# A change to a kernel

A Trainium2 kernel in raw Bass. Each change is traced through the code before it is run; then its result is given, and at the end why.

## The inputs

The reference program's inputs, by name, type and shape:

~~~text
x: float32 [8, 100, 512]
ctx_2048: float32 [8, 361, 512]
g_xattn: float32 [1]
g_ffn: float32 [1]
L0_xattn_Wq: float32 [512, 512]
L0_xattn_bq: float32 [512]
L0_xattn_Wkv: float32 [512, 1024]
L0_xattn_bkv: float32 [1024]
L0_xattn_Wp: float32 [512, 512]
L0_xattn_bp: float32 [512]
L0_ffn_Wg: float32 [16, 512]
L0_ffn_W1: float32 [16, 352, 512]
L0_ffn_W3: float32 [16, 352, 512]
L0_ffn_W2: float32 [16, 512, 352]
L0_ffn_Ws1: float32 [704, 512]
L0_ffn_Ws3: float32 [704, 512]
L0_ffn_Ws2: float32 [512, 704]
~~~

## The kernel

This version passes the check below. Parts that the changes do not touch are left out, as marked.

~~~python
import math
from contextlib import ExitStack
import concourse.bass as bass
from concourse import mybir
def gated_xattn_moe_kernel(
    nc: bass.Bass,
    x: bass.AP,
    ctx_t: bass.AP,
    g_xattn: bass.AP,
    g_ffn: bass.AP,
    wq: bass.AP,
    bq: bass.AP,
    wkv: bass.AP,
    bkv: bass.AP,
    wp: bass.AP,
    bp: bass.AP,
    wg_t: bass.AP,
    w_up: bass.AP,
    w_down: bass.AP,
    out: bass.AP,
):
    f32, bf16, i16 = mybir.dt.float32, mybir.dt.bfloat16, mybir.dt.int16
    ALU, ACT, AX = mybir.AluOpType, mybir.ActivationFunctionType, mybir.AxisListType
    P = 128
    NTOK, D = x.shape
    DC = D // P
    NKEY = ctx_t.shape[2]
    H, HD = 16, 32
    HG = P // HD
    NG = H // HG
    T = (NTOK + P - 1) // P
    TAIL = NTOK - (T - 1) * P
    KT = (NKEY + P - 1) // P
    KPAD = KT * P
    E = wg_t.shape[2]
    EX = w_up.shape[0]
    INTER = w_up.shape[2] // (2 * DC)
    IC = w_down.shape[2] // D
    IW = [min(P, INTER - P * c) for c in range(IC)]
    EG, TOPG, TOPK = 4, 2, 4
    LN_EPS = 1e-5
    QSCALE = 1.0 / math.sqrt(HD)
    LOG255 = math.log(255.0)
    BANK = 512
    BANK_SPANS = lambda banks: [(a * BANK, min(b * BANK, NKEY) - a * BANK) for a, b in zip(banks, banks[1:])]
    MAX_SPANS, MAX_BANK = BANK_SPANS([0, 2, 3, 5, 6]), [0, 2]
    EXP_SPANS, EXP_BANK = BANK_SPANS([0, 2, 4, 6]), [3, 5]
    NM, NE, OUT_BANK = len(MAX_SPANS), len(EXP_SPANS), 7
    ctx = ExitStack()
    with ctx:
        def sb(name, shape, dt):
            return ctx.enter_context(nc.sbuf_tensor(name, shape, dt))
        def sem(name):
            return ctx.enter_context(nc.semaphore(name))
        key_parts = nc.dram_tensor("key_parts", [KPAD, H * P], bf16, kind="Internal").ap()
        arena_a = sb("arena_a", [P, DC * KPAD], f32)
        arena_b = sb("arena_b", [P, 4608], f32)
        x_sb = sb("x_sb", [P, T, D], f32)
        w_qkv = sb("w_qkv", [P, 3, DC, D], f32)
        bias_rows = sb("bias_rows", [P, 3, D], f32)
        bv_col = sb("bv_col", [P, NG], f32)
        xt = sb("xt", [P, T * D], f32)
        q_t = sb("q_t", [P, H, T * P], bf16)
        v_q = sb("v_q", [P, KT, D], bf16)
# ... lines 65 to 67 left out
        proj_r = sb("proj_r", [P, 2, D], f32)
        parts = sb("parts", [P, 2, H, HG, HD], bf16)
        ident = sb("ident", [P, P], f32)
        gates = sb("gates", [P, 2], f32)
# ... lines 72 to 89 left out
        score = sb("score", [P, T, E], f32)
        tok = sb("tok", [P, T], f32)
        grp = sb("grp", [P, T, EG], f32)
        grp_rank = sb("grp_rank", [P, T, EG], f32)
        rank = sb("rank", [P, T, E], f32)
        weight = sb("weight", [P, T, EX], f32)
        before = sb("before", [P, E, E], f32)
        before_g = sb("before_g", [P, EG, EG], f32)
        ps = ctx.enter_context(nc.psum_tensor("ps", [P, 8, BANK], f32))
        ps_flat = ps[:, :, :].rearrange("p b n -> p (b n)")
        ctx_sb = arena_a[:, :].rearrange("p (k n) -> p k n", k=DC)
        def bf_view(a, cols):
            return arena_a[:, a:a + cols // 2].bitcast(bf16)
# ... lines 103 to 105 left out
        p_bf = [bf_view(half * (4 + i), KPAD) for i in range(2)]
        p_t = [bf_view(half * (6 + i), KPAD).rearrange("p (c q) -> p c q", q=P) for i in range(2)]
        UPC, DNC = 2 * DC * INTER, IC * D
        up_sb = [arena_a[:, i * (UPC + DNC):i * (UPC + DNC) + UPC].rearrange("p (w k n) -> p w k n", w=2, k=DC)
                 for i in range(2)]
        down_sb = [arena_a[:, i * (UPC + DNC) + UPC:(i + 1) * (UPC + DNC)].rearrange("p (c n) -> p c n", c=IC)
                   for i in range(2)]
        xn = arena_b[:, 0:T * D].rearrange("p (t d) -> p t d", t=T)
        v_f = arena_b[:, 0:KPAD]
        v_i = arena_b[:, KPAD:KPAD + half].bitcast(i16)
# ... lines 116 to 120 left out
        x2_t = q_f32[:, DC * T * P:2 * DC * T * P].rearrange("p (k q) -> p k q", k=DC)
        y_sb = v_q[:, :, :].rearrange("p c d -> p (c d)").bitcast(f32)[:, 0:T * D].rearrange("p (t d) -> p t d", t=T)
        wp_sb = w_qkv[:, 0, :, :]
        h_act = proj_f
        h_mul = proj_d
        h_t = proj_r
        rank_tmp = arena_b[:, 0:T * E * E].rearrange("p (t e f) -> p t e f", t=T, e=E)
        rank_eq = arena_b[:, T * E * E:2 * T * E * E].rearrange("p (t e f) -> p t e f", t=T, e=E)
        s_x, s_wq, s_wk, s_wv, s_wp, s_small = map(sem, ["x_in", "wq_in", "wk_in", "wv_in", "wp_in", "small_in"])
        s_ctx = sem("ctx_in")
        s_pad = sem("pads_zeroed")
# ... lines 132 to 135 left out
        s_tr = sem("transposes_done")
# ... lines 137 to 142 left out
        s_mid = sem("middle_part_ready")
        s_parts = sem("low_part_ready")
# ... lines 145 to 161 left out
        s_av = sem("head_output_done")
# ... lines 163 to 169 left out
        s_lg = sem("logits_done")
        s_lgc = sem("logits_centred")
        s_sc = sem("score_exps_done")
        s_w = sem("routing_weights_ready")
        s_up_in = [sem("up_weights_in_0"), sem("up_weights_in_1")]
        s_dn_in = [sem("down_weights_in_0"), sem("down_weights_in_1")]
        s_h = sem("up_products_done")
        s_silu = sem("silu_done")
        s_hm = sem("hidden_ready")
        s_htr = sem("hidden_transposes_done")
        s_ht = sem("hidden_transposed_copied")
        s_y = sem("down_product_done")
        s_ya = sem("expert_added")
        s_store = sem("output_ready")
        s_done = sem("output_stored")
        s_dve = sem("dve_chain")
        s_act = sem("act_chain")
        s_pool = sem("pool_chain")
        s_sp = sem("sp_waits_passed")
        NP = T + KT
        def spread(a, shape):
            return a.unsqueeze(2).to_broadcast(shape)
        NTILE = H * T
        UN = 2 * T
        BODIES = NTILE // UN
        EB = EX // 2
        block = ctx.enter_context(nc.Block())
        @block.sync
        def _(sp):
            sp.wait_ge(s_pad, 1)
            sp.dma_start(x_sb[:, 0:T - 1, :], x[0:(T - 1) * P, :].rearrange("(t p) d -> p t d", p=P)).then_inc(s_x, 16)
            sp.dma_start(x_sb[0:TAIL, T - 1, :], x[(T - 1) * P:NTOK, :]).then_inc(s_x, 16)
            sp.dma_start(w_qkv[:, 0, :, :], wq.rearrange("(k p) n -> p k n", p=P)).then_inc(s_wq, 16)
            sp.dma_start(bias_rows[:, 0, :], bq.unsqueeze(0).to_broadcast([P, D])).then_inc(s_small, 16)
            sp.dma_start(bias_rows[:, 1, :], bkv[0:D].unsqueeze(0).to_broadcast([P, D])).then_inc(s_small, 16)
            sp.dma_start(bias_rows[:, 2, :], bp.unsqueeze(0).to_broadcast([P, D])).then_inc(s_small, 16)
            sp.dma_start(gates[:, 0:1], g_xattn.unsqueeze(0).to_broadcast([P, 1])).then_inc(s_small, 16)
# ... lines 207 to 229 left out
            def wait_tile(sem_, value):
                sp.wait_ge(sem_, value)
                sp.sem_inc(s_sp, 1)
# ... lines 233 to 235 left out
            def transpose_p(n, k):
                wait_tile(s_conv, n - 1)
                if not isinstance(n, int) or n >= 4:
                    wait_tile(s_av, n - 3)
                sp.dma_start_transpose(p_t[k % 2], p_bf[k % 2]).then_inc(s_pt[k % 2], 16)
            def tiles(i, first, last):
                for k in range(UN):
                    n = i * UN + k
                    if not first or k >= 2:
                        transpose_p(n, k)
                    if k == 2:
                        if not first:
                            wait_tile(s_qb, NE * (i * UN))
                        load_keys(i * 2 + 1, 1)
                    if k == T + 2 and not last:
                        wait_tile(s_qb, NE * (i * UN + T))
                        load_keys(i * 2 + 2, 0)
# ... lines 253 to 258 left out
            tiles(BODIES - 1, False, True)
            for k in range(2):
                transpose_p(NTILE + k, k)
            def load_expert(e, slot):
                sp.dma_start(arena_a[:, slot * (UPC + DNC):slot * (UPC + DNC) + UPC].unsqueeze(1),
                             w_up[bass.ds(e, 1)].rearrange("e p n -> p e n")).then_inc(s_up_in[slot], 16)
                sp.dma_start(arena_a[:, slot * (UPC + DNC) + UPC:(slot + 1) * (UPC + DNC)].unsqueeze(1),
                             w_down[bass.ds(e, 1)].rearrange("e p n -> p e n")).then_inc(s_dn_in[slot], 16)
            sp.wait_ge(s_av, NTILE)
            load_expert(0, 0)
            load_expert(1, 1)
            with sp.Fori(1, EB) as b:
                for slot in range(2):
                    sp.wait_ge(s_y, (b * 2 + slot - 1) * T)
                    load_expert(b * 2 + slot, slot)
            for t in range(T):
                rows = P if t < T - 1 else TAIL
                sp.wait_ge(s_store, t + 1)
                sp.dma_start(out[t * P:t * P + rows, :], y_sb[0:rows, t, :]).then_inc(s_done, 16)
            sp.wait_ge(s_done, 16 * T)
        @block.tensor
        def _(pe):
            mm = nc.tensor.matmul
            def transpose_tokens(src, done, ready, wait_count, copied, base):
                for t in range(T):
                    pe.wait_ge(ready, wait_count(t))
# ... lines 285 to 307 left out
            NV = (NKEY + BANK - 1) // BANK
# ... lines 309 to 347 left out
            def before_tile(i, k, d):
                return (i, k - d) if k >= d else (i - 1, k - d + UN)
# ... lines 350 to 387 left out
            transpose_tokens(xn, s_tr, s_xn, lambda t: T + t + 1, s_xt, T)
            pe.wait_ge(s_xt, 2 * T)
            for t in range(T):
                for k in range(DC):
                    last = mm(ps[:, 4, t * E:(t + 1) * E], x2_t[:, k, t * P:(t + 1) * P], wg_sb[:, k, :],
                              start=(k == 0), stop=(k == DC - 1))
            last.then_inc(s_lg, 1)
            def up(b, slot, t, u):
                for w in range(2):
                    for k in range(DC):
                        last = mm(ps[:, 2 * (t % 2) + w, 0:INTER], x2_t[:, k, t * P:(t + 1) * P],
                                  up_sb[slot][:, w, k, :], start=(k == 0), stop=(k == DC - 1))
                last.then_inc(s_h, 1)
            def down(b, slot, t, u):
                pe.wait_ge(s_hm, u + 1)
                for c in range(IC):
                    last = nc.tensor.transpose(ps[0:IW[c], 4, c * P:(c + 1) * P],
                                               h_mul[:, u_par(t, slot), c * P:c * P + IW[c]], ident[:, :])
                last.then_inc(s_htr, 1)
                pe.wait_ge(s_ht, u + 1)
                for c in range(IC):
                    last = mm(ps[:, 6 + u_par(t, slot), :], h_t[0:IW[c], u_par(t, slot), c * P:(c + 1) * P],
                              down_sb[slot][0:IW[c], c, :], start=(c == 0), stop=(c == IC - 1))
                last.then_inc(s_y, 1)
            def u_par(t, slot):
                return (slot * T + t) % 2
            def experts(b, first):
                for slot in range(2):
                    pe.wait_ge(s_up_in[slot], 16 * (b + 1))
                    pe.wait_ge(s_dn_in[slot], 16 * (b + 1))
                    for t in range(T):
                        u = (b * 2 + slot) * T + t
                        if not (first and slot == 0 and t == 0):
                            pe.wait_ge(s_hm, u)
                        up(b, slot, t, u)
                        down(b, slot, t, u)
            pe.wait_ge(s_lgc, 1)
            experts(0, True)
            with pe.Fori(1, EB) as b:
                experts(b, False)
        @block.scalar
        def _(act):
            chain = [0]
            def link(ins):
                chain[0] += 1
                ins.then_inc(s_act, 1)
                act.wait_ge(s_act, chain[0])
            act.wait_ge(s_var, 1)
            nc.scalar.activation(std[:, :], std[:, :], ACT.Sqrt).then_inc(s_std, 1)
            def copy_transposed(done, count, copied, dst, scale=None):
                for t in range(T):
                    act.wait_ge(done, count + t + 1)
                    src = ps[:, t % 2, :].rearrange("p (k q) -> p k q", k=DC)
                    if scale is None:
                        last = nc.scalar.copy(dst[:, :, t * P:(t + 1) * P], src)
                    else:
                        for k in range(DC):
                            last = nc.scalar.activation(dst[:, k, t * P:(t + 1) * P], src[:, k, :], ACT.Copy,
                                                        scale=scale[:, k:k + 1])
                    last.then_inc(copied, 1)
# ... lines 448 to 461 left out
            NV = (NKEY + BANK - 1) // BANK
# ... lines 463 to 489 left out
            def tiles(i, first):
                for k in range(UN):
                    n = i * UN + k
                    exps(i, n, k)
                    if k >= 3:
                        keep_output(i, n - 3, k - 3)
                    elif not first:
                        keep_output(i - 1, n - 3, k - 3 + UN)
# ... lines 498 to 503 left out
            copy_transposed(s_otr, 0, s_ot, attn_t, v_step)
            act.wait_ge(s_var, 2)
            nc.scalar.activation(std[:, :], std[:, :], ACT.Sqrt).then_inc(s_std, 1)
            copy_transposed(s_tr, T, s_xt, x2_t)
            act.wait_ge(s_lgc, 1)
            nc.scalar.activation(score[:, :, :], logit[:, :, :], ACT.Exp).then_inc(s_sc, 1)
            def hidden(u, k):
                act.wait_ge(s_h, u + 1)
                nc.scalar.activation(h_act[:, k % 2, 0:INTER], ps[:, 2 * (k % T % 2), 0:INTER], ACT.Silu
                                     ).then_inc(s_silu, 1)
                act.wait_ge(s_htr, u + 1)
                for c in range(IC):
                    last = nc.scalar.copy(h_t[0:IW[c], k % 2, c * P:(c + 1) * P], ps[0:IW[c], 4, c * P:(c + 1) * P])
                last.then_inc(s_ht, 1)
            with act.Fori(0, EB) as b:
                for k in range(2 * T):
                    hidden(b * 2 * T + k, k)
        @block.vector
        def _(dve):
            v = nc.vector
            chain = [0]
            def link(ins):
                chain[0] += 1
                ins.then_inc(s_dve, 1)
                dve.wait_ge(s_dve, chain[0])
# ... lines 529 to 576 left out
            NV = (NKEY + BANK - 1) // BANK
# ... lines 578 to 611 left out
            def tiles(i, first, base):
                for k in range(UN):
                    n = i * UN + k
                    if k >= 2:
                        to_bf16(i, n, k - 2)
                    elif not first:
                        to_bf16(i - 1, n, k - 2 + UN)
                    maximum(i, n, k, base)
# ... lines 620 to 651 left out
            link(v.tensor_reduce(grp[:, :, :], score[:, :, :].rearrange("p t (g e) -> p t g e", g=EG), AX.X, ALU.max))
            def ranks(dst, a, n, mask, tmp, eq):
                shape = [P, T, n, n]
                other, own = a.unsqueeze(2).to_broadcast(shape), a.unsqueeze(3).to_broadcast(shape)
                v.tensor_tensor(tmp, other, own, ALU.is_gt)
                link(v.tensor_tensor(eq, other, own, ALU.is_equal))
                link(v.tensor_tensor(eq, eq, mask.unsqueeze(1).to_broadcast(shape), ALU.mult))
                link(v.tensor_tensor(tmp, tmp, eq, ALU.add))
                link(v.tensor_reduce(dst, tmp, AX.X, ALU.add))
            dve.wait_ge(s_tr, 2 * T)
            small = lambda a: arena_b[:, a:a + T * EG * EG].rearrange("p (t e f) -> p t e f", t=T, e=EG)
            dve.wait_ge(s_pool, 4)
            ranks(grp_rank[:, :, :], grp[:, :, :], EG, before_g[:, :, :], small(0), small(T * EG * EG))
            link(v.tensor_scalar(grp[:, :, :], grp_rank[:, :, :], TOPG - 0.5, None, ALU.is_lt))
            link(v.tensor_scalar(grp_rank[:, :, :], grp[:, :, :], -1.0, None, ALU.add))
            by_group = lambda a: a.rearrange("p t (g e) -> p t g e", g=EG)
# ... lines 668 to 670 left out
            link(v.tensor_tensor(by_group(logit[:, :, :]), by_group(logit[:, :, :]),
                                 grp_rank[:, :, :].unsqueeze(3).to_broadcast(gs), ALU.add))
            ranks(rank[:, :, :], logit[:, :, :], E, before[:, :, :], rank_tmp, rank_eq)
            link(v.tensor_scalar(rank[:, :, :], rank[:, :, :], TOPK - 0.5, None, ALU.is_lt))
            v.memset(weight[:, :, E:EX], 1.0)
            link(v.tensor_tensor(weight[:, :, 0:E], rank[:, :, :], score[:, :, :], ALU.mult))
            v.memset(y_sb[:, :, :], 0.0).then_inc(s_ya, 1)
            def expert_tile(b, k):
                slot, t = divmod(k, T)
                u = b * 2 * T + k
                dve.wait_ge(s_silu, u + 1)
                v.tensor_tensor(h_mul[:, k % 2, 0:INTER], ps[:, 2 * (t % 2) + 1, 0:INTER], h_act[:, k % 2, 0:INTER],
                                ALU.mult).then_inc(s_hm, 1)
                dve.wait_ge(s_y, u + 1)
                dve.wait_ge(s_ya, u + 1)
                v.scalar_tensor_tensor(y_sb[:, t, :], ps[:, 6 + k % 2, :], weight[:, t, bass.ds(b * 2 + slot, 1)],
                                       y_sb[:, t, :], ALU.mult, ALU.add).then_inc(s_ya, 1)
            with dve.Fori(0, EB) as b:
                for k in range(2 * T):
                    expert_tile(b, k)
            dve.wait_ge(s_ya, EX * T + 1)
            for t in range(T):
                v.scalar_tensor_tensor(y_sb[:, t, :], y_sb[:, t, :], gates[:, 1:2], x_sb[:, t, :],
                                       ALU.mult, ALU.add).then_inc(s_store, 1)
        @block.gpsimd
        def _(pool):
            p = nc.gpsimd
            p.memset(x_sb[:, T - 1, :], 0.0).then_inc(s_pad, 1)
            p.memset(ctx_sb[:, :, NKEY:KPAD], 0.0).then_inc(s_pool, 1)
            p.memset(ident[:, :], 0.0).then_inc(s_pool, 1)
            pool.wait_ge(s_pool, 2)
            p.affine_select(out=ident[:, :], in_=ident[:, :], compare_op=ALU.not_equal, fill=1.0, base=0,
                            pattern=[[-1, P]], channel_multiplier=1).then_inc(s_ident, 1)
            p.memset(before[:, :, :], 1.0).then_inc(s_pool, 1)
            pool.wait_ge(s_pool, 3)
            p.affine_select(out=before[:, :, :], in_=before[:, :, :], compare_op=ALU.is_gt, fill=0.0, base=0,
                            pattern=[[1, E], [-1, E]], channel_multiplier=0).then_inc(s_pool, 1)
            p.memset(before_g[:, :, :], 1.0).then_inc(s_ident, 1)
            pool.wait_ge(s_ident, 2)
            p.affine_select(out=before_g[:, :, :], in_=before_g[:, :, :], compare_op=ALU.is_gt, fill=0.0, base=0,
                            pattern=[[1, EG], [-1, EG]], channel_multiplier=0).then_inc(s_pool, 1)
            for kt in range(KT):
                j = T + kt
                b = j % 2
                heads = lambda a: a.rearrange("p (h d) -> p h d", h=H)
                pool.wait_ge(s_kd, kt + 1)
                pool.wait_ge(s_hi, kt + 1)
                p.tensor_tensor(heads(proj_r[:, b, :]), heads(proj_d[:, b, :]), parts[:, b, :, 0, :],
                                ALU.subtract).then_inc(s_rest, 1)
                pool.wait_ge(s_rest, kt + 1)
                pool.wait_ge(s_mid, kt + 1)
                p.tensor_tensor(parts[:, b, :, 2, :], heads(proj_r[:, b, :]), parts[:, b, :, 1, :],
                                ALU.subtract).then_inc(s_parts, 1)
def kernel(**inputs):
    import numpy as _np
    import concourse.bacc as _bacc
    from concourse import mybir as _mybir
    from concourse.bass_utils import run_bass_kernel_spmd as _run
    P = 128
    a = {k: _np.asarray(v) for k, v in inputs.items()}
    x, ctx = a["x"], a["ctx_2048"]
    D = x.shape[-1]
    DC = D // P
    w1, w3, w2 = a["L0_ffn_W1"], a["L0_ffn_W3"], a["L0_ffn_W2"]
    E, I = w1.shape[:2]
    s1 = a["L0_ffn_Ws1"].reshape(-1, I, D)
    s3 = a["L0_ffn_Ws3"].reshape(-1, I, D)
    s2 = a["L0_ffn_Ws2"].reshape(D, -1, I).transpose(1, 0, 2)
    IC = (I + P - 1) // P
    def up(w):
        return w.reshape(-1, I, DC, P).transpose(0, 3, 2, 1)
    def down(w):
        full = _np.zeros((w.shape[0], IC * P, D), w.dtype)
        full[:, :I] = w.transpose(0, 2, 1)
        return full.reshape(-1, IC, P, D).transpose(0, 2, 1, 3)
    ups = _np.stack([_np.concatenate([up(w1), up(s1)]), _np.concatenate([up(w3), up(s3)])], axis=2)
    downs = _np.concatenate([down(w2), down(s2)])
    laid = {
        "x": x.reshape(-1, D),
        "ctx_t": ctx.reshape(-1, DC, P).transpose(2, 1, 0),
        "g_xattn": a["g_xattn"],
        "g_ffn": a["g_ffn"],
        "wq": a["L0_xattn_Wq"],
        "bq": a["L0_xattn_bq"],
        "wkv": a["L0_xattn_Wkv"],
        "bkv": a["L0_xattn_bkv"],
        "wp": a["L0_xattn_Wp"],
        "bp": a["L0_xattn_bp"],
        "wg_t": a["L0_ffn_Wg"].reshape(E, DC, P).transpose(2, 1, 0),
        "w_up": ups.reshape(ups.shape[0], P, -1),
        "w_down": downs.reshape(downs.shape[0], P, -1),
    }
    laid = {k: _np.ascontiguousarray(v) for k, v in laid.items()}
    nc = _bacc.Bacc("TRN2", target_bir_lowering=False, num_devices=1)
    args = [nc.dram_tensor(f"in_{k}", v.shape, _mybir.dt.from_np(v.dtype), kind="ExternalInput").ap()
            for k, v in laid.items()]
    args.append(nc.dram_tensor("out_0", laid["x"].shape, _mybir.dt.float32, kind="ExternalOutput").ap())
    gated_xattn_moe_kernel(nc, *args)
    r = _run(nc, [{f"in_{k}": v for k, v in laid.items()}], core_ids=[0])
    return r.results[0]["out_0"].reshape(x.shape)
~~~

## The check

Each version is built for the chip and then run in the instruction-level simulator with its race detector on. The run must end, and the outputs must be finite and agree with the reference within bounds. A version can fail by a data race, a semaphore race, a deadlock, NaN or inf, wrong values, a read of memory that it has not written, or a refusal by the build. The simulator fills memory that was never written with NaN and refuses most reads of bytes that still belong to an earlier tile.

## Change 1, to the kernel above

~~~diff
--- before.py
+++ after.py
@@ -38,6 +38,8 @@
     IC = w_down.shape[2] // D
     IW = [min(P, INTER - P * c) for c in range(IC)]
     EG, TOPG, TOPK = 4, 2, 4
+    SHARED = EX - E
+    MAXT = (NTOK * TOPK - E) // P + E + 1
     LN_EPS = 1e-5
     QSCALE = 1.0 / math.sqrt(HD)
     LOG255 = math.log(255.0)
@@ -53,6 +55,8 @@
         def sem(name):
             return ctx.enter_context(nc.semaphore(name))
         key_parts = nc.dram_tensor("key_parts", [KPAD, H * P], bf16, kind="Internal").ap()
+        expert_in = nc.dram_tensor("expert_in", [(MAXT + 1) * P, D], f32, kind="Internal").ap()
+        expert_out = nc.dram_tensor("expert_out", [(MAXT + 1) * P, D], f32, kind="Internal").ap()
         arena_a = sb("arena_a", [P, DC * KPAD], f32)
         arena_b = sb("arena_b", [P, 4608], f32)
         x_sb = sb("x_sb", [P, T, D], f32)
@@ -92,7 +96,29 @@
         grp = sb("grp", [P, T, EG], f32)
         grp_rank = sb("grp_rank", [P, T, EG], f32)
         rank = sb("rank", [P, T, E], f32)
-        weight = sb("weight", [P, T, EX], f32)
+        sel = sb("sel", [P, T, E], f32)
+        sel_before = sb("sel_before", [P, T, E], f32)
+        sel_total = sb("sel_total", [P, E], f32)
+        slot_of = sb("slot_of", [P, T, E], f32)
+        slot_j = sb("slot_j", [P, TOPK, T], f32)
+        slot_i = sb("slot_i", [P, TOPK, T], mybir.dt.int32)
+        weight_j = sb("weight_j", [P, TOPK, T], f32)
+        valid = sb("valid", [P, 1], f32)
+        count = sb("count", [P, E], f32)
+        thresholds = sb("thresholds", [P, T - 1], f32)
+        tiles_of = sb("tiles_of", [P, E], f32)
+        first_tile = sb("first_tile", [P, E], f32)
+        end_tile = sb("end_tile", [P, E], f32)
+        tile_no = sb("tile_no", [P, MAXT], f32)
+        tile_expert = sb("tile_expert", [P, MAXT], f32)
+        tile_tmp = sb("tile_tmp", [P, MAXT], f32)
+        n_pairs = sb("n_pairs", [P, 2], mybir.dt.int32)
+        weight_col = sb("weight_col", [P, MAXT], mybir.dt.int32)
+        weight_need = sb("weight_need", [P, MAXT], mybir.dt.int32)
+        end_step = sb("end_step", [P, E], mybir.dt.int32)
+        iota_i = sb("iota_i", [P, MAXT], mybir.dt.int32)
+        upper = sb("upper", [P, P], f32)
+        ones = sb("ones", [P, P], f32)
         before = sb("before", [P, E, E], f32)
         before_g = sb("before_g", [P, EG, EG], f32)
         ps = ctx.enter_context(nc.psum_tensor("ps", [P, 8, BANK], f32))
@@ -106,10 +132,10 @@
         p_bf = [bf_view(half * (4 + i), KPAD) for i in range(2)]
         p_t = [bf_view(half * (6 + i), KPAD).rearrange("p (c q) -> p c q", q=P) for i in range(2)]
         UPC, DNC = 2 * DC * INTER, IC * D
-        up_sb = [arena_a[:, i * (UPC + DNC):i * (UPC + DNC) + UPC].rearrange("p (w k n) -> p w k n", w=2, k=DC)
-                 for i in range(2)]
-        down_sb = [arena_a[:, i * (UPC + DNC) + UPC:(i + 1) * (UPC + DNC)].rearrange("p (c n) -> p c n", c=IC)
-                   for i in range(2)]
+        SLOT = UPC + DNC
+        x_rows = xt[:, 0:2 * D].rearrange("p (b d) -> p b d", b=2)
+        xe_t = xt[:, 2 * D:4 * D].rearrange("p (b k q) -> p b k q", b=2, k=DC)
+        y_rows = xt[:, 4 * D:6 * D].rearrange("p (b d) -> p b d", b=2)
         xn = arena_b[:, 0:T * D].rearrange("p (t d) -> p t d", t=T)
         v_f = arena_b[:, 0:KPAD]
         v_i = arena_b[:, KPAD:KPAD + half].bitcast(i16)
@@ -124,8 +150,16 @@
         h_act = proj_f
         h_mul = proj_d
         h_t = proj_r
-        rank_tmp = arena_b[:, 0:T * E * E].rearrange("p (t e f) -> p t e f", t=T, e=E)
-        rank_eq = arena_b[:, T * E * E:2 * T * E * E].rearrange("p (t e f) -> p t e f", t=T, e=E)
+        v_q32 = v_q[:, :, :].rearrange("p c d -> p (c d)").bitcast(f32)
+        rank_tmp = arena_a[:, 2 * SLOT:2 * SLOT + T * E * E].rearrange("p (t e f) -> p t e f", t=T, e=E)
+        rank_eq = v_q32[:, T * D:T * D + T * E * E].rearrange("p (t e f) -> p t e f", t=T, e=E)
+        part_words = parts[:, :, :, :, :].rearrange("p b h g d -> p (b h g d)").bitcast(f32)
+        past = part_words[:, 0:MAXT * E].rearrange("p (s e) -> p s e", e=E)
+        prefix = part_words[:, MAXT * E:(MAXT + E) * E].rearrange("p (e f) -> p e f", f=E)
+        over = part_words[:, (MAXT + E) * E:(MAXT + E + T - 1) * E].rearrange("p (e t) -> p e t", e=E)
+        pick = part_words[:, (MAXT + E + T - 1) * E:(MAXT + E + 2 * T - 1) * E].rearrange("p (t e) -> p t e", e=E)
+        NGATHER = 8
+        gathered = arena_b[:, 0:NGATHER * D].rearrange("p (b d) -> p b d", b=NGATHER)
         s_x, s_wq, s_wk, s_wv, s_wp, s_small = map(sem, ["x_in", "wq_in", "wk_in", "wv_in", "wp_in", "small_in"])
         s_ctx = sem("ctx_in")
         s_pad = sem("pads_zeroed")
@@ -170,29 +204,42 @@
         s_lg = sem("logits_done")
         s_lgc = sem("logits_centred")
         s_sc = sem("score_exps_done")
-        s_w = sem("routing_weights_ready")
-        s_up_in = [sem("up_weights_in_0"), sem("up_weights_in_1")]
-        s_dn_in = [sem("down_weights_in_0"), sem("down_weights_in_1")]
+        s_sel = sem("selection_ready")
+        s_pos = sem("positions_done")
+        s_slots = sem("slots_ready")
+        s_zero = sem("zeros_ready")
+        s_xz = sem("expert_in_zeroed")
+        s_scat = [sem(f"tokens_scattered_{j}") for j in range(TOPK)]
+        s_win = [sem("weights_in_0"), sem("weights_in_1")]
+        s_wready = sem("expert_weights_ready")
+        s_xr = [sem("expert_rows_in_0"), sem("expert_rows_in_1")]
+        s_xtr = sem("expert_rows_transposes_done")
+        s_xec = sem("expert_rows_transposed_copied")
         s_h = sem("up_products_done")
         s_silu = sem("silu_done")
         s_hm = sem("hidden_ready")
         s_htr = sem("hidden_transposes_done")
         s_ht = sem("hidden_transposed_copied")
         s_y = sem("down_product_done")
-        s_ya = sem("expert_added")
+        s_ya = sem("down_product_read")
+        s_ys = [sem("expert_rows_out_0"), sem("expert_rows_out_1")]
+        s_gat = [sem(f"outputs_gathered_{b}") for b in range(NGATHER)]
+        s_comb = sem("output_combined")
         s_store = sem("output_ready")
         s_done = sem("output_stored")
         s_dve = sem("dve_chain")
         s_act = sem("act_chain")
         s_pool = sem("pool_chain")
         s_sp = sem("sp_waits_passed")
+        def rows_in(s, q):
+            return 16 * (s // 2 + 1) if isinstance(s, int) else (s - q) * 8 + 16
         NP = T + KT
         def spread(a, shape):
             return a.unsqueeze(2).to_broadcast(shape)
         NTILE = H * T
         UN = 2 * T
         BODIES = NTILE // UN
-        EB = EX // 2
+        SU = SHARED * T
         block = ctx.enter_context(nc.Block())
         @block.sync
         def _(sp):
@@ -259,18 +306,27 @@
             tiles(BODIES - 1, False, True)
             for k in range(2):
                 transpose_p(NTILE + k, k)
-            def load_expert(e, slot):
-                sp.dma_start(arena_a[:, slot * (UPC + DNC):slot * (UPC + DNC) + UPC].unsqueeze(1),
-                             w_up[bass.ds(e, 1)].rearrange("e p n -> p e n")).then_inc(s_up_in[slot], 16)
-                sp.dma_start(arena_a[:, slot * (UPC + DNC) + UPC:(slot + 1) * (UPC + DNC)].unsqueeze(1),
-                             w_down[bass.ds(e, 1)].rearrange("e p n -> p e n")).then_inc(s_dn_in[slot], 16)
+            def load_weights(n):
+                slot = n % 2
+                sp.dma_start(arena_a[:, slot * SLOT:slot * SLOT + UPC], w_up[n]).then_inc(s_win[slot], 16)
+                sp.dma_start(arena_a[:, slot * SLOT + UPC:(slot + 1) * SLOT], w_down[n]).then_inc(s_win[slot], 16)
             sp.wait_ge(s_av, NTILE)
-            load_expert(0, 0)
-            load_expert(1, 1)
-            with sp.Fori(1, EB) as b:
-                for slot in range(2):
-                    sp.wait_ge(s_y, (b * 2 + slot - 1) * T)
-                    load_expert(b * 2 + slot, slot)
+            load_weights(0)
+            load_weights(1)
+            for n in range(2, EX):
+                sp.wait_ge(s_win[n % 2], 32 * (n // 2))
+                sp.sem_inc(s_wready, 1)
+                if n - 2 < SHARED:
+                    sp.wait_ge(s_y, T * (n - 1))
+                else:
+                    if n - 2 == SHARED:
+                        sp.wait_ge(s_slots, 1)
+                    e = n - 2 - SHARED
+                    sp.wait_ge(s_y, sp.value_load(end_step[0:1, e:e + 1], min_val=1, max_val=SU + MAXT))
+                load_weights(n)
+            for n in range(EX, EX + 2):
+                sp.wait_ge(s_win[n % 2], 32 * (n // 2))
+                sp.sem_inc(s_wready, 1)
             for t in range(T):
                 rows = P if t < T - 1 else TAIL
                 sp.wait_ge(s_store, t + 1)
@@ -392,39 +448,84 @@
                     last = mm(ps[:, 4, t * E:(t + 1) * E], x2_t[:, k, t * P:(t + 1) * P], wg_sb[:, k, :],
                               start=(k == 0), stop=(k == DC - 1))
             last.then_inc(s_lg, 1)
-            def up(b, slot, t, u):
-                for w in range(2):
-                    for k in range(DC):
-                        last = mm(ps[:, 2 * (t % 2) + w, 0:INTER], x2_t[:, k, t * P:(t + 1) * P],
-                                  up_sb[slot][:, w, k, :], start=(k == 0), stop=(k == DC - 1))
-                last.then_inc(s_h, 1)
-            def down(b, slot, t, u):
+            pe.wait_ge(s_sel, 1)
+            flat = lambda a: a.rearrange("p t e -> p (t e)")
+            mm(ps[:, 5, 0:T * E], upper[:, :], flat(sel[:, :, :]), start=True, stop=False)
+            mm(ps[:, 5, 0:T * E], ones[:, :], flat(sel_before[:, :, :]), start=False, stop=True)
+            mm(ps[:, 6, 0:E], ones[:, :], sel_total[:, :], start=True, stop=True).then_inc(s_pos, 1)
+            def up(src, col, q, w):
+                for k in range(DC):
+                    last = mm(ps[:, 1 + 2 * q + w, 0:INTER], src(k),
+                              arena_a[:, bass.ds(col + (w * DC + k) * INTER, INTER)],
+                              start=(k == 0), stop=(k == DC - 1))
+                return last
+            def transpose_hidden(u, q):
                 pe.wait_ge(s_hm, u + 1)
+                if not isinstance(u, int) or u >= 1:
+                    pe.wait_ge(s_ht, u)
                 for c in range(IC):
-                    last = nc.tensor.transpose(ps[0:IW[c], 4, c * P:(c + 1) * P],
-                                               h_mul[:, u_par(t, slot), c * P:c * P + IW[c]], ident[:, :])
+                    last = nc.tensor.transpose(ps[0:IW[c], 5, c * P:(c + 1) * P],
+                                               h_mul[:, q, c * P:c * P + IW[c]], ident[:, :])
                 last.then_inc(s_htr, 1)
+            def down(u, col, q):
                 pe.wait_ge(s_ht, u + 1)
+                if not isinstance(u, int) or u >= 2:
+                    pe.wait_ge(s_ya, u - 1)
                 for c in range(IC):
-                    last = mm(ps[:, 6 + u_par(t, slot), :], h_t[0:IW[c], u_par(t, slot), c * P:(c + 1) * P],
-                              down_sb[slot][0:IW[c], c, :], start=(c == 0), stop=(c == IC - 1))
+                    last = mm(ps[:, 6 + q, :], h_t[0:IW[c], q, c * P:(c + 1) * P],
+                              arena_a[0:IW[c], bass.ds(col + UPC + c * D, D)], start=(c == 0), stop=(c == IC - 1))
                 last.then_inc(s_y, 1)
-            def u_par(t, slot):
-                return (slot * T + t) % 2
-            def experts(b, first):
-                for slot in range(2):
-                    pe.wait_ge(s_up_in[slot], 16 * (b + 1))
-                    pe.wait_ge(s_dn_in[slot], 16 * (b + 1))
-                    for t in range(T):
-                        u = (b * 2 + slot) * T + t
-                        if not (first and slot == 0 and t == 0):
-                            pe.wait_ge(s_hm, u)
-                        up(b, slot, t, u)
-                        down(b, slot, t, u)
-            pe.wait_ge(s_lgc, 1)
-            experts(0, True)
-            with pe.Fori(1, EB) as b:
-                experts(b, False)
+            def transpose_rows(s, q):
+                pe.wait_ge(s_xr[q], rows_in(s, q))
+                if not isinstance(s, int) or s >= 1:
+                    pe.wait_ge(s_xec, s)
+                for k in range(DC):
+                    last = nc.tensor.transpose(ps[:, 0, k * P:(k + 1) * P], x_rows[:, q, k * P:(k + 1) * P],
+                                               ident[:, :])
+                last.then_inc(s_xtr, 1)
+            for u in range(SU):
+                part, t = divmod(u, T)
+                q = u % 2
+                if t == 0:
+                    pe.wait_ge(s_wready, part + 1)
+                src = lambda k: x2_t[:, k, t * P:(t + 1) * P]
+                if u >= 2:
+                    pe.wait_ge(s_hm, u - 1)
+                up(src, (part % 2) * SLOT, q, 0)
+                if u:
+                    transpose_hidden(u - 1, 1 - q)
+                up(src, (part % 2) * SLOT, q, 1).then_inc(s_h, 1)
+                if u:
+                    down(u - 1, ((u - 1) // T % 2) * SLOT, 1 - q)
+            transpose_rows(0, 0)
+            def routed(s, q, col, col_before):
+                u = SU + s
+                src = lambda k: xe_t[:, q, k, :]
+                pe.wait_ge(s_xec, s + 1)
+                pe.wait_ge(s_hm, u - 1)
+                up(src, col, q, 0)
+                transpose_hidden(u - 1, 1 - q)
+                up(src, col, q, 1).then_inc(s_h, 1)
+                transpose_rows(s + 1, 1 - q)
+                down(u - 1, col_before, 1 - q)
+            def column(s):
+                pe.wait_ge(s_wready, pe.value_load(weight_need[0:1, bass.ds(s, 1)], min_val=1, max_val=EX))
+                return column_at(s)
+            def column_at(s):
+                return pe.value_load(weight_col[0:1, bass.ds(s, 1)], min_val=0, max_val=SLOT)
+            def pair(b):
+                c0 = column(b * 2)
+                c1_before = ((SU - 1) // T % 2) * SLOT if isinstance(b, int) and b == 0 else column_at(b * 2 - 1)
+                routed(b * 2, 0, c0, c1_before)
+                c1 = column(b * 2 + 1)
+                routed(b * 2 + 1, 1, c1, c0)
+            pe.wait_ge(s_slots, 1)
+            pairs = pe.value_load(n_pairs[0:1, 0:1], min_val=E // 2, max_val=MAXT // 2)
+            pair(0)
+            with pe.Fori(1, pairs) as b:
+                pair(b)
+            transpose_hidden(SU + pairs * 2 - 1, 1)
+            down(SU + pairs * 2 - 1, column_at(pairs * 2 - 1), 1)
         @block.scalar
         def _(act):
             chain = [0]
@@ -507,17 +608,32 @@
             copy_transposed(s_tr, T, s_xt, x2_t)
             act.wait_ge(s_lgc, 1)
             nc.scalar.activation(score[:, :, :], logit[:, :, :], ACT.Exp).then_inc(s_sc, 1)
-            def hidden(u, k):
+            def silu(u, q):
                 act.wait_ge(s_h, u + 1)
-                nc.scalar.activation(h_act[:, k % 2, 0:INTER], ps[:, 2 * (k % T % 2), 0:INTER], ACT.Silu
-                                     ).then_inc(s_silu, 1)
+                nc.scalar.activation(h_act[:, q, 0:INTER], ps[:, 1 + 2 * q, 0:INTER], ACT.Silu).then_inc(s_silu, 1)
+            def copy_hidden(u, q):
                 act.wait_ge(s_htr, u + 1)
                 for c in range(IC):
-                    last = nc.scalar.copy(h_t[0:IW[c], k % 2, c * P:(c + 1) * P], ps[0:IW[c], 4, c * P:(c + 1) * P])
+                    last = nc.scalar.copy(h_t[0:IW[c], q, c * P:(c + 1) * P], ps[0:IW[c], 5, c * P:(c + 1) * P])
                 last.then_inc(s_ht, 1)
-            with act.Fori(0, EB) as b:
-                for k in range(2 * T):
-                    hidden(b * 2 * T + k, k)
+            def copy_rows(s, q):
+                act.wait_ge(s_xtr, s + 1)
+                nc.scalar.copy(xe_t[:, q, :, :], ps[:, 0, :].rearrange("p (k q) -> p k q", k=DC)).then_inc(s_xec, 1)
+            for u in range(SU):
+                if u:
+                    copy_hidden(u - 1, (u - 1) % 2)
+                silu(u, u % 2)
+            copy_rows(0, 0)
+            def routed(s, q):
+                copy_hidden(SU + s - 1, 1 - q)
+                silu(SU + s, q)
+                copy_rows(s + 1, 1 - q)
+            act.wait_ge(s_slots, 1)
+            pairs = act.value_load(n_pairs[0:1, 0:1], min_val=E // 2, max_val=MAXT // 2)
+            with act.Fori(0, pairs) as b:
+                for q in range(2):
+                    routed(b * 2 + q, q)
+            copy_hidden(SU + pairs * 2 - 1, 1)
         @block.vector
         def _(dve):
             v = nc.vector
@@ -658,10 +774,11 @@
                 link(v.tensor_tensor(eq, eq, mask.unsqueeze(1).to_broadcast(shape), ALU.mult))
                 link(v.tensor_tensor(tmp, tmp, eq, ALU.add))
                 link(v.tensor_reduce(dst, tmp, AX.X, ALU.add))
-            dve.wait_ge(s_tr, 2 * T)
-            small = lambda a: arena_b[:, a:a + T * EG * EG].rearrange("p (t e f) -> p t e f", t=T, e=EG)
-            dve.wait_ge(s_pool, 4)
-            ranks(grp_rank[:, :, :], grp[:, :, :], EG, before_g[:, :, :], small(0), small(T * EG * EG))
+            small = lambda a: a.rearrange("p t e f -> p (t e f)")[:, 0:T * EG * EG].rearrange(
+                "p (t e f) -> p t e f", t=T, e=EG)
+            dve.wait_ge(s_pool, 8)
+            dve.wait_ge(s_av, NTILE)
+            ranks(grp_rank[:, :, :], grp[:, :, :], EG, before_g[:, :, :], small(rank_tmp), small(rank_eq))
             link(v.tensor_scalar(grp[:, :, :], grp_rank[:, :, :], TOPG - 0.5, None, ALU.is_lt))
             link(v.tensor_scalar(grp_rank[:, :, :], grp[:, :, :], -1.0, None, ALU.add))
             by_group = lambda a: a.rearrange("p t (g e) -> p t g e", g=EG)
@@ -671,27 +788,97 @@
             link(v.tensor_tensor(by_group(logit[:, :, :]), by_group(logit[:, :, :]),
                                  grp_rank[:, :, :].unsqueeze(3).to_broadcast(gs), ALU.add))
             ranks(rank[:, :, :], logit[:, :, :], E, before[:, :, :], rank_tmp, rank_eq)
-            link(v.tensor_scalar(rank[:, :, :], rank[:, :, :], TOPK - 0.5, None, ALU.is_lt))
-            v.memset(weight[:, :, E:EX], 1.0)
-            link(v.tensor_tensor(weight[:, :, 0:E], rank[:, :, :], score[:, :, :], ALU.mult))
-            v.memset(y_sb[:, :, :], 0.0).then_inc(s_ya, 1)
-            def expert_tile(b, k):
-                slot, t = divmod(k, T)
-                u = b * 2 * T + k
+            link(v.tensor_scalar(sel[:, :, :], rank[:, :, :], TOPK - 0.5, None, ALU.is_lt))
+            link(v.tensor_scalar(sel[:, T - 1, :], sel[:, T - 1, :], valid[:, 0:1], None, ALU.mult))
+            link(v.memset(sel_before[:, 0, :], 0.0))
+            for t in range(1, T):
+                link(v.tensor_tensor(sel_before[:, t, :], sel_before[:, t - 1, :], sel[:, t - 1, :], ALU.add))
+            v.tensor_tensor(sel_total[:, :], sel_before[:, T - 1, :], sel[:, T - 1, :], ALU.add).then_inc(s_sel, 1)
+            for j in range(TOPK):
+                link(v.scalar_tensor_tensor(pick[:, :, :], rank[:, :, :], float(j), score[:, :, :],
+                                            ALU.is_equal, ALU.mult))
+                link(v.tensor_reduce(weight_j[:, j, :], pick[:, :, :], AX.X, ALU.add))
+            dve.wait_ge(s_pos, 1)
+            link(v.tensor_copy(count[:, :], ps[:, 6, 0:E]))
+            shape = [P, E, T - 1]
+            link(v.tensor_tensor(over[:, :, :], count[:, :].unsqueeze(2).to_broadcast(shape),
+                                 thresholds[:, :].unsqueeze(1).to_broadcast(shape), ALU.is_gt))
+            link(v.tensor_reduce(tiles_of[:, :], over[:, :, :], AX.X, ALU.add))
+            link(v.tensor_scalar(tiles_of[:, :], tiles_of[:, :], 1.0, None, ALU.add))
+            link(v.tensor_tensor(prefix[:, :, :], before[:, :, :],
+                                 tiles_of[:, :].unsqueeze(1).to_broadcast([P, E, E]), ALU.mult))
+            link(v.tensor_reduce(first_tile[:, :], prefix[:, :, :], AX.X, ALU.add))
+            link(v.tensor_tensor(end_tile[:, :], first_tile[:, :], tiles_of[:, :], ALU.add))
+            link(v.tensor_scalar(end_step[:, :], end_tile[:, :], float(SU), None, ALU.add))
+            for less in range(2):
+                link(v.tensor_scalar(n_pairs[:, less:less + 1], end_tile[:, E - 1:E], 0.5, 0.25 - less, ALU.mult, ALU.add))
+            link(v.tensor_scalar(first_tile[:, :], first_tile[:, :], float(P), None, ALU.mult))
+            link(v.tensor_tensor(slot_of[:, :, :], ps[:, 5, 0:T * E].rearrange("p (t e) -> p t e", t=T),
+                                 first_tile[:, :].unsqueeze(1).to_broadcast([P, T, E]), ALU.add))
+            for j in range(TOPK):
+                link(v.scalar_tensor_tensor(pick[:, :, :], rank[:, :, :], float(j), slot_of[:, :, :],
+                                            ALU.is_equal, ALU.mult))
+                link(v.tensor_reduce(slot_j[:, j, :], pick[:, :, :], AX.X, ALU.add))
+            link(v.tensor_copy(slot_i[:, :, :], slot_j[:, :, :]))
+            shape = [P, MAXT, E]
+            link(v.tensor_tensor(past[:, :, :], end_tile[:, :].unsqueeze(1).to_broadcast(shape),
+                                 tile_no[:, :].unsqueeze(2).to_broadcast(shape), ALU.is_le))
+            link(v.tensor_reduce(tile_expert[:, :], past[:, :, :], AX.X, ALU.add))
+            link(v.tensor_scalar(tile_expert[:, :], tile_expert[:, :], float(E - 1), None, ALU.min))
+            link(v.tensor_scalar(weight_need[:, :], tile_expert[:, :], float(SHARED + 1), None, ALU.add))
+            link(v.tensor_scalar(weight_col[:, :], tile_expert[:, :], 0.5, -0.25, ALU.mult, ALU.add))
+            link(v.tensor_scalar(tile_tmp[:, :], weight_col[:, :], -2.0, None, ALU.mult))
+            link(v.tensor_tensor(tile_tmp[:, :], tile_tmp[:, :], tile_expert[:, :], ALU.add))
+            v.tensor_scalar(weight_col[:, :], tile_tmp[:, :], float(SLOT), None, ALU.mult).then_inc(s_slots, 1)
+            def gate(u, q):
                 dve.wait_ge(s_silu, u + 1)
-                v.tensor_tensor(h_mul[:, k % 2, 0:INTER], ps[:, 2 * (t % 2) + 1, 0:INTER], h_act[:, k % 2, 0:INTER],
+                if not isinstance(u, int) or u >= 2:
+                    dve.wait_ge(s_htr, u - 1)
+                v.tensor_tensor(h_mul[:, q, 0:INTER], ps[:, 2 + 2 * q, 0:INTER], h_act[:, q, 0:INTER],
                                 ALU.mult).then_inc(s_hm, 1)
+            def keep_shared(u):
+                part, t = divmod(u, T)
                 dve.wait_ge(s_y, u + 1)
-                dve.wait_ge(s_ya, u + 1)
-                v.scalar_tensor_tensor(y_sb[:, t, :], ps[:, 6 + k % 2, :], weight[:, t, bass.ds(b * 2 + slot, 1)],
-                                       y_sb[:, t, :], ALU.mult, ALU.add).then_inc(s_ya, 1)
-            with dve.Fori(0, EB) as b:
-                for k in range(2 * T):
-                    expert_tile(b, k)
-            dve.wait_ge(s_ya, EX * T + 1)
-            for t in range(T):
-                v.scalar_tensor_tensor(y_sb[:, t, :], y_sb[:, t, :], gates[:, 1:2], x_sb[:, t, :],
-                                       ALU.mult, ALU.add).then_inc(s_store, 1)
+                if part == 0:
+                    v.tensor_copy(y_sb[:, t, :], ps[:, 6 + u % 2, :]).then_inc(s_ya, 1)
+                else:
+                    dve.wait_ge(s_ya, u)
+                    v.tensor_tensor(y_sb[:, t, :], ps[:, 6 + u % 2, :], y_sb[:, t, :], ALU.add).then_inc(s_ya, 1)
+            def keep_routed(s, q, stored):
+                dve.wait_ge(s_y, SU + s + 1)
+                if stored is not None:
+                    dve.wait_ge(s_ys[q], stored)
+                v.tensor_copy(y_rows[:, q, :], ps[:, 6 + (SU + q) % 2, :]).then_inc(s_ya, 1)
+            for u in range(SU):
+                gate(u, u % 2)
+                if u:
+                    keep_shared(u - 1)
+            gate(SU, 0)
+            keep_shared(SU - 1)
+            gate(SU + 1, 1)
+            keep_routed(0, 0, None)
+            pairs = dve.value_load(n_pairs[0:1, 0:1], min_val=E // 2, max_val=MAXT // 2)
+            before_last = dve.value_load(n_pairs[0:1, 1:2], min_val=E // 2 - 1, max_val=MAXT // 2 - 1)
+            with dve.Fori(1, pairs) as b:
+                gate(SU + b * 2, 0)
+                keep_routed(b * 2 - 1, 1, b * 16 - 16)
+                gate(SU + b * 2 + 1, 1)
+                keep_routed(b * 2, 0, b * 16)
+            keep_routed(pairs * 2 - 1, 1, before_last * 16)
+            for n in range(T * TOPK):
+                t, j = divmod(n, TOPK)
+                rows = P if t < T - 1 else TAIL
+                dve.wait_ge(s_gat[n % NGATHER], 16 * (n // NGATHER + 1))
+                if n == 0:
+                    dve.wait_ge(s_ya, SU)
+                if j:
+                    dve.wait_ge(s_comb, n)
+                v.scalar_tensor_tensor(y_sb[0:rows, t, :], gathered[0:rows, n % NGATHER, :], weight_j[0:rows, j, t:t + 1],
+                                       y_sb[0:rows, t, :], ALU.mult, ALU.add).then_inc(s_comb, 1)
+                if j == TOPK - 1:
+                    dve.wait_ge(s_comb, n + 1)
+                    v.scalar_tensor_tensor(y_sb[0:rows, t, :], y_sb[0:rows, t, :], gates[0:rows, 1:2],
+                                           x_sb[0:rows, t, :], ALU.mult, ALU.add).then_inc(s_store, 1)
         @block.gpsimd
         def _(pool):
             p = nc.gpsimd
@@ -709,6 +896,17 @@
             pool.wait_ge(s_ident, 2)
             p.affine_select(out=before_g[:, :, :], in_=before_g[:, :, :], compare_op=ALU.is_gt, fill=0.0, base=0,
                             pattern=[[1, EG], [-1, EG]], channel_multiplier=0).then_inc(s_pool, 1)
+            p.memset(ones[:, :], 1.0).then_inc(s_pool, 1)
+            pool.wait_ge(s_pool, 6)
+            p.affine_select(out=upper[:, :], in_=ones[:, :], compare_op=ALU.is_gt, fill=0.0, base=0,
+                            pattern=[[1, P]], channel_multiplier=-1).then_inc(s_pool, 1)
+            p.affine_select(out=valid[:, :], in_=ones[:, 0:1], compare_op=ALU.is_gt, fill=0.0, base=TAIL,
+                            pattern=[[0, 1]], channel_multiplier=-1).then_inc(s_zero, 1)
+            p.iota(iota_i[:, :], [[1, MAXT]], base=0, channel_multiplier=0).then_inc(s_zero, 1)
+            pool.wait_ge(s_zero, 2)
+            p.tensor_copy(tile_no[:, :], iota_i[:, :]).then_inc(s_zero, 1)
+            pool.wait_ge(s_zero, 3)
+            p.tensor_scalar(thresholds[:, :], tile_no[:, 1:T], float(P), None, ALU.mult).then_inc(s_pool, 1)
             for kt in range(KT):
                 j = T + kt
                 b = j % 2
@@ -721,6 +919,45 @@
                 pool.wait_ge(s_mid, kt + 1)
                 p.tensor_tensor(parts[:, b, :, 2, :], heads(proj_r[:, b, :]), parts[:, b, :, 1, :],
                                 ALU.subtract).then_inc(s_parts, 1)
+            pool.wait_ge(s_mid, KT)
+            pool.wait_ge(s_parts, KT)
+            p.memset(proj_r[:, 0, :], 0.0).then_inc(s_zero, 1)
+            pool.wait_ge(s_zero, 4)
+            pool.dma_start(expert_in.rearrange("(n p) d -> p n d", p=P),
+                           proj_r[:, 0, :].unsqueeze(1).to_broadcast([P, MAXT + 1, D])).then_inc(s_xz, 16)
+            pool.wait_ge(s_slots, 1)
+            pool.wait_ge(s_xz, 16)
+            for n in range(T * TOPK):
+                t, j = divmod(n, TOPK)
+                rows = P if t < T - 1 else TAIL
+                p.indirect_dma_start(out=expert_in, out_offset=bass.IndirectOffsetOnAxis(ap=slot_i[0:rows, j, t:t + 1], axis=0),
+                                     in_=xn[0:rows, t, :], in_offset=None).then_inc(s_scat[j], 16)
+            for j in range(TOPK):
+                pool.wait_ge(s_scat[j], 16 * T)
+            def load_rows(s, q):
+                pool.dma_start(x_rows[:, q, :], expert_in[bass.ds(s * P, P), :]).then_inc(s_xr[q], 16)
+            def store_rows(s, q):
+                pool.wait_ge(s_ya, SU + s + 1)
+                pool.dma_start(expert_out[bass.ds(s * P, P), :], y_rows[:, q, :]).then_inc(s_ys[q], 16)
+            load_rows(0, 0)
+            load_rows(1, 1)
+            pairs = pool.value_load(n_pairs[0:1, 0:1], min_val=E // 2, max_val=MAXT // 2)
+            with pool.Fori(0, pairs) as b:
+                for q in range(2):
+                    s = b * 2 + q
+                    pool.wait_ge(s_xtr, s + 1)
+                    load_rows(s + 2, q)
+                    store_rows(s, q)
+            for q in range(2):
+                pool.wait_ge(s_ys[q], pairs * 16)
+            for n in range(T * TOPK):
+                t, j = divmod(n, TOPK)
+                rows = P if t < T - 1 else TAIL
+                if n >= NGATHER:
+                    pool.wait_ge(s_comb, n - NGATHER + 1)
+                p.indirect_dma_start(out=gathered[0:rows, n % NGATHER, :], out_offset=None, in_=expert_out,
+                                     in_offset=bass.IndirectOffsetOnAxis(ap=slot_i[0:rows, j, t:t + 1], axis=0)
+                                     ).then_inc(s_gat[n % NGATHER], 16)
 def kernel(**inputs):
     import numpy as _np
     import concourse.bacc as _bacc
@@ -743,8 +980,8 @@
         full = _np.zeros((w.shape[0], IC * P, D), w.dtype)
         full[:, :I] = w.transpose(0, 2, 1)
         return full.reshape(-1, IC, P, D).transpose(0, 2, 1, 3)
-    ups = _np.stack([_np.concatenate([up(w1), up(s1)]), _np.concatenate([up(w3), up(s3)])], axis=2)
-    downs = _np.concatenate([down(w2), down(s2)])
+    ups = _np.stack([_np.concatenate([up(s1), up(w1)]), _np.concatenate([up(s3), up(w3)])], axis=2)
+    downs = _np.concatenate([down(s2), down(w2)])
     laid = {
         "x": x.reshape(-1, D),
         "ctx_t": ctx.reshape(-1, DC, P).transpose(2, 1, 0),
~~~

### Trace

1. The diff, hunk by hunk.
 - Constants: `SHARED`, `MAXT`. DRAM `expert_in`, `expert_out`, `(MAXT + 1) * P` rows each.
 - SBUF: `weight` goes; `sel`, `slot_of`, `slot_i`, `weight_j`, `n_pairs`, `weight_col`, `end_step`, `upper`, `ones` and others come.
 - Views: `x_rows`, `xe_t`, `y_rows` in `xt`; `rank_tmp` in `arena_a` past `2 * SLOT`; `rank_eq` in `v_q`; `past`, `prefix`, `over`, `pick` in `parts`; `gathered` in `arena_b`.
 - Semaphores: `s_win`, `s_wready`, `s_xz`, `s_xr`, `s_slots` and others.
 - SP: `load_weights(n)` for shared then routed experts, with `s_wready` increments between.
 - PE: position matmuls in banks 5 and 6; up in banks 1 to 4, hidden transposes in 5, down in 6 and 7, row transposes in 0; software pipelined.
 - ACT: `silu`, `copy_hidden`, `copy_rows`. DVE: routing arithmetic, `gate`, `keep_*`, combine. Pool: constants, zero fill, scatter, loads, stores, gather. Host: shared experts placed first.

2. New constants on Pool. `s_pool` counts 1, 2, 3, then 4 and 5 from the `before` and `before_g` selects, except that the first memset of `before_g` adds to `s_ident`: the order gives ctx 1, ident 2, before 3, before select 4, before_g select 5, ones 6, upper 7, thresholds 8. `pool.wait_ge(s_pool, 6)` and `dve.wait_ge(s_pool, 8)` agree with these. `upper` is read by PE after `s_sel`, which DVE raises after its wait for 8. Closed.

3. Position matmuls. Bank 5 takes a start matmul and an accumulating one over the same columns; bank 6 takes a single one. Could PE overwrite bank 5 before `slot_of` reads it? `transpose_hidden(0)` waits `s_hm` 1, from `gate(0)`, which DVE issues after the linked `slot_of` read. `gate(0)` closes it.

4. Integer conversions. `n_pairs` from 0.5·total + 0.25: total 33 gives 16.75, hence 17 if the conversion rounds to nearest; total 34 gives 17.25, hence 17. `weight_col` uses 0.5·e − 0.25: e = 1 gives 0, e = 2 gives 1, so `tile_tmp` is e mod 2. The Trainium skill does not state the rounding; this point decides nothing below.

5. Up banks and hidden buffers. At u = 2 PE waits `s_hm` 1 before rewriting banks 1 and 2; `gate(0)` follows `s_silu` 1, so both readers of tile 0 are done. `h_mul` at u = 2 is rewritten after `s_htr` 1. `h_t` slot 0 is rewritten by `copy_hidden(2)` after `s_htr` 3; `down(0)` was issued before that transpose, and the skill's TensorE page says matmuls complete in program order. Closed for tile against tile.

6. Does anything else still hold `h_t` slot 0? `h_t = proj_r`, and Pool issues the zero fill of `expert_in` from `proj_r[:, 0, :]`, incrementing `s_xz`. The only wait on that new semaphore is `pool.wait_ge(s_xz, 16)`, after `s_slots`. ACT's first write to `h_t[..., 0, ...]` is `copy_hidden(0, 0)`, gated by `s_htr` 1, from PE after `s_hm` 1 from DVE. None of these follows a Pool increment made after the fill. So the DMA's read and ACT's write have no semaphore between them. The fill is issued before the attention loop ends and would in practice be long finished, but no line orders it. A possible data race, kept open.

7. Weight handover, SP side. `load_weights(0)` and `load_weights(1)` are issued. For n = 2: `sp.wait_ge(s_win[0], 32)`, `sp.sem_inc(s_wready, 1)` makes it 1, then, as 0 < `SHARED`, `sp.wait_ge(s_y, T * (n - 1))` asks for `s_y` ≥ T. Only after that comes `load_weights(2)`, and only in the trip n = 3 does `s_wready` reach 2.

8. Weight handover, PE side. Each u does up 0, `transpose_hidden(u - 1)`, up 1, `down(u - 1)`; each `down` adds 1 to `s_y`. At u = 0 PE waits `s_wready` 1, which SP gives; there is no down. At u = 1 it runs `down(0)`, `s_y` = 1. A middle trip u = 3 gives `s_y` = 3. At u = T − 1, `down(T - 2)` gives `s_y` = T − 1.

9. At u = T, `part` is 1 and `t` is 0, so PE first runs `pe.wait_ge(s_wready, part + 1)`, needing 2. The T-th down, `down(T - 1)`, is at the end of this same trip. Is there another source for either count? `s_wready` is increased only on SP, in the n loop and in the closing loop after it, all but the first behind the n = 2 wait. `s_y` is increased only in `down`. SP needs `s_y` = T and sees T − 1; PE needs `s_wready` = 2 and sees 1. SP and PE wait on each other for ever.

10. Does the size of `SHARED` matter? With `SHARED` = 1 the loop ends at u = T − 1, and `pair(0)` calls `column(0)`, whose `weight_need` is at least `SHARED + 1` = 2, again before `down(SU - 1)`. The same cycle. Data and timing play no part, since both weights have already arrived; SP simply announces the second only after the first is fully consumed.

11. Remaining routed path, briefly. Loads: `rows_in` gives 16 for s = 0 and 1, 32 for s = 2 and 3, matching one load per slot. `store_rows(s)` waits `s_ya` SU + s + 1 after `load_rows(s + 2)` is issued, so PE can get the row tile it needs before `down` for tile s. `keep_routed(2b - 1, 1, 16b - 16)` waits for the b − 1 earlier stores of its slot. These counts agree, though execution does not get there.

12. `gathered` overwrites `xn` only after Pool's `s_scat` waits at 16·T. `rank_tmp` is written after `s_av` reaches `NTILE`, so the transposed attention tiles there are already read. Both close on those waits.

13. Weighing. The unordered reuse of `proj_r` in step 6 comes earlier in the program, at tile 0, but the two accesses lie far apart in time and it is only a possible fault. The cycle in steps 7 to 9 is met on every schedule: at the start of the second shared expert SP holds at `s_y` ≥ T and PE at `s_wready` ≥ 2. The forecast is a deadlock, with a reported data race on `proj_r` as the second choice.

Verdict before the run: it deadlocks (chance of passing: 3 in 100).

### Result

The version failed with a data race.

~~~text
RaceCondition: Single-core race (core 0)
WRITE(proj_r) without proper synchronization with prior op READ(proj_r) that updates expert_in_zeroed to 16, but this WRITE only waited on expert_in_zeroed >= 0. The prior op is SDMA packets on SWDGE queue 0 (qPoolDynamic) engines 0,1,2,3,4,5,6,7,8,9,10,11,12,13,14,15 (#0 on engine 0).
Prior Instruction I-11477 :  PL DMACopy wait:S[zeros_ready]>=4 out=[dt.float32@expert_in_set:[[512, 128], [65536, 42], [1, 512]]] in=[dt.float32@proj_r_set:[[1024, 128], [0, 42], [1, 512]]] queue=qPoolDynamic mode=Copy oob_is_err=True cce_op=AluOpType.bypass single_packet=False ant_dge_precooked=False  update:S[expert_in_zeroed]+=16
Current Instruction I-8544 : ACT TensorCopy wait:S[hidden_transposes_done]>=1 out=[dt.float32@proj_r_set:[[1024, 128], [1, 128]]] in=[dt.float32@ps_set+2560:[[4096, 128], [1, 128]]] 
~~~

## Trying a fix

Step 6 found this race: I-11477 is the fill reading `proj_r`, I-8544 is `copy_hidden(0, 0)`, which waits for `expert_in_zeroed` >= 0, not 16. ACT needs that wait before its first `h_t` write. The deadlock of steps 7 to 10 also stands; SP must announce part n - 1 before awaiting part n - 2.

~~~diff
--- before.py
+++ after.py
@@ -314,6 +314,8 @@
             load_weights(0)
             load_weights(1)
+            sp.wait_ge(s_win[0], 32)
+            sp.sem_inc(s_wready, 1)
             for n in range(2, EX):
-                sp.wait_ge(s_win[n % 2], 32 * (n // 2))
+                sp.wait_ge(s_win[(n + 1) % 2], 32 * ((n + 1) // 2))
                 sp.sem_inc(s_wready, 1)
                 if n - 2 < SHARED:
@@ -325,5 +327,5 @@
                     sp.wait_ge(s_y, sp.value_load(end_step[0:1, e:e + 1], min_val=1, max_val=SU + MAXT))
                 load_weights(n)
-            for n in range(EX, EX + 2):
+            for n in range(EX + 1, EX + 2):
                 sp.wait_ge(s_win[n % 2], 32 * (n // 2))
                 sp.sem_inc(s_wready, 1)
@@ -620,4 +622,5 @@
                 act.wait_ge(s_xtr, s + 1)
                 nc.scalar.copy(xe_t[:, q, :, :], ps[:, 0, :].rearrange("p (k q) -> p k q", k=DC)).then_inc(s_xec, 1)
+            act.wait_ge(s_xz, 16)
             for u in range(SU):
                 if u:
~~~

ACT now waits for all 16 increments of the fill, which Pool issues before it waits for `s_slots`, so no cycle arises. SP gives `s_wready` 2 before it asks for `s_y` of T; the announcements still total EX, and each load still follows the last use of its slot. The risk is the routed path: integer rounding, scatter and gather. Chance of passing: 72 in 100.

The patched version passed the check.

The run confirms that the whole patched version passes the check, routed path included; it was not run on a chip. The wait cures the race on `proj_r`. Standing before the loop, it also holds `silu(0, 0)` until the fill has landed, though that writes no `h_t`. On SP, load n now follows the arrival of weights n - 1, so those two loads cannot overlap. No run tested the SP hunks alone: the deadlock rests on the code.

## Why change 1 failed

The deciding rule is on the Trainium skill's DMA page: only the full completion count shows that all of a DMA's data has landed, and with it that its source has been read. A compute engine can learn this by a wait for that count, its own or one that a later semaphore hands on to it. The count reached Pool, but no signal that Pool raised after it leads to ACT's write. Before the change no printed DMA read `proj_r`; its printed readers were Pool's second subtraction, whose completion `s_parts` signals, and, under the name `h_t`, PE's matmuls in `down`, whose completion `s_y` signals.

On a chip the order is missing too. Harm is unclear: the fill starts long before, and a late read would put hidden values only into rows that the scatter does not overwrite, which the code does not gather.

The trace in hindsight. Step 6 found the exact pair; step 13 ranked it wrongly: "the two accesses lie far apart in time and it is only a possible fault". That weighs timing, whereas the message judges by the count waited on. A missing wait is missing on every schedule, and the write at u = 1 comes before PE's stop at u = T, as step 13 itself noted. The printed check, "with its race detector on", should have put the race first.

The cycle in steps 7 to 10 holds in the code, but no run showed it: the race ended the failing run first.

To carry over. When a change makes a DMA read a buffer that another name reuses, look for a wait on that DMA's full count ahead of the first compute write by the other name, made by the writing engine or handed on to it by a later semaphore. Under a race detector rank such a missing wait by program position, not by how far apart in time the accesses seem.
